# A change to a kernel

A Trainium2 kernel in raw Bass. Each change is traced through the code before it is run; then its result is given, and at the end why.

## The inputs

The reference program's inputs, by name, type and shape:

~~~text
L0_attn_x: float32 [4, 512, 256]
L0_attn_Wx: float32 [512, 256]
L0_attn_Wz: float32 [512, 256]
L0_attn_WB: float32 [8192, 256]
L0_attn_WC: float32 [8192, 256]
L0_attn_Wdt: float32 [64, 256]
L0_attn_Wlam: float32 [64, 256]
L0_attn_Wth: float32 [4096, 256]
L0_attn_A_log: float32 [64]
L0_attn_Bn_w: float32 [128]
L0_attn_Cn_w: float32 [128]
L0_attn_B_bias: float32 [64, 128]
L0_attn_C_bias: float32 [64, 128]
L0_attn_Wout: float32 [256, 512]
L0_ffn_Wr: float32 [64, 256]
L0_ffn_Wg: float32 [64, 256, 96]
L0_ffn_Wu: float32 [64, 256, 96]
L0_ffn_Wd: float32 [64, 96, 256]
~~~

## The kernel

This version passes the check below. Parts that the changes do not touch are left out, as marked.

~~~python
from contextlib import ExitStack
import numpy as np
import concourse.bass as bass
from concourse import mybir
F32 = mybir.dt.float32
F32R = mybir.dt.float32r
ALU = mybir.AluOpType
ACT = mybir.ActivationFunctionType
AX_X = mybir.AxisListType.X
P = 128
BATCH, SEQ, D = 4, 512, 256
KD = D // P
NE, NI, TOPK = 64, 96, 8
GE = 4
GT = GE * NI // P
NG = NE // GE
# ... lines 17 to 19 left out
TT = SEQ // P
LAG = 2
NH, HP, NS = 64, 8, 128
NP = NH // 2
CL = 64
NC = SEQ // CL
DIN = NH * HP
KI = DIN // P
UN = 4
PW = 2 * HP
ROWW = 2 * SEQ + NC
BCW, THW = 4 * KD * P, KD * P
# ... lines 32 to 34 left out
class Event:
    unit = 1
    def __init__(self, all_events, ctx, nc, name, ahead=0):
        self.sem, self.ahead = ctx.enter_context(nc.semaphore(name)), 1 + ahead
# ... lines 39 to 41 left out
    def wait(self, eng, count):
        if isinstance(count, int) and count + self.ahead <= 1:
            return
        eng.wait_ge(self.sem, count * self.unit + self.ahead)
    def hold(self, eng, count):
        self.wait(eng, count)
        eng.nop(nofuse=True)
    def mark(self, ins):
        ins.then_inc(self.sem, self.unit)
# ... lines 51 to 53 left out
    n, c, ins = len(pairs) * 3, 0, None
# ... lines 55 to 60 left out
def build(nc, x_in, w_ffn, w_router, w_bc, w_th, w_x, w_z, w_dtl, w_dth, a_log, w_out, bias_in, norm_w_in,
          sel_ffn_in, ident_in, cst_in, out):
    with ExitStack() as ctx:
        events = []
        def ev(name, ahead=0):
            return Event(events, ctx, nc, name, ahead)
# ... lines 67 to 70 left out
        bank = [ctx.enter_context(nc.psum_tensor(f"bank{i}", [P, SEQ], F32)) for i in range(8)]
        sb = sb_in(ctx)
        xT = sb("xT", [P, KD, SEQ])
# ... lines 74 to 80 stand in the diff
        ident = sb("ident", [P, P])
        wr_sb = sb("wr_sb", [P, KD, NE])
        CST = {}
        at_col = 0
        for n, w in (("shift_mask", SEQ), ("diag_mask", SEQ), ("last_row", 1), ("head_mask", 32 * (NC - 1)),
# ... lines 86 to 92 left out
        with ExitStack() as ffn_ctx:
            sb = sb_in(ffn_ctx)
            sel_raw = sb("sel_raw", [2 * GE, GT, P])
            lmax, wsum, wrec = sb("lmax", [P, TT]), sb("wsum", [P, TT]), sb("wrec", [P, TT])
            lg, ex, rest, wsel, comb = (sb(n, [P, TT, NE]) for n in ("lg", "ex", "rest", "wsel", "comb"))
            top = sb("top", [P, TT, TOPK])
# ... lines 99 to 103 left out
            sg, h1, hf = ([sb(f"{n}{i}", [P, SEQ]) for i in range(2)] for n in ("sg", "h1_", "hf"))
# ... lines 105 to 108 left out
        sb = sb_in(attn_ctx)
        xbc = [sb(f"xbc{i}", [P, 4, SEQ]) for i in range(4)]
        rot = [sb(f"rot{i}", [P, 4, SEQ]) for i in range(2)]
        tmp = sb("tmp", [P, 4, SEQ])
        sn, cs = ([sb(f"{n}{i}", [P, SEQ]) for i in range(2)] for n in ("sn", "cs"))
        ths, turns, rnd, nfr = (sb(n, [P, SEQ]) for n in ("ths", "turns", "rnd", "nfr"))
        sqt = sb("sqt", [P, 4, SEQ])
        sqs = sb("sqs", [P, 2, SEQ])
        btr = sb("btr", [P, 2, SEQ])
# ... lines 118 to 121 left out
        st_in = sb("st_in", [P, 32 * NC])
        st = sb("st", [P, 32 * NC])
        ysb = sb("ysb", [P, TT, DIN])
        decay_t = sb("decay_t", [P, NC, NP, 2])
        rows = sb("rows", [P, ROWW], F32R)
        rrow = sb("rrow", [P, 4, SEQ], F32R)
        wb_raw, th_raw = ([sb(f"{n}{i}", [P, w]) for i in range(2)] for n, w in (("wb_raw", BCW), ("th_raw", THW)))
        wb_hi, wb_lo = ([sb(f"{n}{i}", [P, BCW], F32R) for i in range(2)] for n in ("wb_hi", "wb_lo"))
        th_hi, th_lo = ([sb(f"{n}{i}", [P, THW], F32R) for i in range(2)] for n in ("th_hi", "th_lo"))
        wx_sb = xbc[3][:, 0:KD, :]
        wz_sb = xbc[0][:, 0:KD, :]
        wo_sb = xbc[0][:, KD:, :].rearrange("p a b -> p (a b)").rearrange("p (f m) -> p f m", f=KI)
        wdtl_sb, wdth_sb = sb("wdtl_sb", [P, KD, 2 * NH]), sb("wdth_sb", [P, KD, NH])
        neg_a = sb("neg_a", [NH, 1])
        bias = sb("bias", [P, NP, 4])
        norm_w = sb("norm_w", [P, 4])
        stdr = sb("stdr", [8, SEQ])
        rc_in, rc, rc_hi, rc_lo = sb("rc_in", [P, 32]), sb("rc", [P, 32]), sb("rc_hi", [P, 32], F32R), sb("rc_lo", [P, 32], F32R)
# ... lines 140 to 153 stand in the diff
        oml = tmp[:, 2, TT * NH:].rearrange("p (t n) -> p t n", t=TT)
        dlt = tmp[:, 3, 0:TT * NH].rearrange("p (t n) -> p t n", t=TT)
        coef = tmp[:, 3, TT * NH:].rearrange("p (t n) -> p t n", t=TT)
        hrow_hi = rows[0:NH, :]
        hrow_lo = rrow[0:NH, :, :].rearrange("p a b -> p (a b)")[:, 0:ROWW]
        silu_z = rot[0]
        gated = rot[1]
        row_dram = nc.dram_tensor("row_dram", [NP, 4, ROWW], F32R, kind="Internal").ap().bitcast(F32)
        rr_dram = [nc.dram_tensor(f"rr_dram{i}", [2, 8, SEQ], F32R, kind="Internal").ap().bitcast(F32) for i in range(2)]
# ... lines 163 to 165 left out
        e_init, e_phase = ev("e_init"), ev("e_phase")
        e_mean, e_xc, e_sq, e_var, e_std, e_rstd, e_xn, e_xh, e_xl = (
            ev(n) for n in "e_mean e_xc e_sq e_var e_std e_rstd e_xn e_xh e_xl".split())
        e_lg, e_sub, e_ex, e_chain, e_comb, e_ct, e_ch, e_cl = (
            ev(n) for n in "e_lg e_sub e_ex e_chain e_comb e_ct e_ch e_cl".split())
        e_hz = ev("e_hz")
        e_g, e_u, e_cb, e_down = ev("e_g"), ev("e_u"), ev("e_cb", 2 * GT), ev("e_down")
        e_silu, e_h1, e_h = ev("e_silu", 2), ev("e_h1", 2), ev("e_h", 2)
        e_hh, e_hl = ev("e_hh", LAG), ev("e_hl", LAG)
        e_wA, e_wP = ev("e_wA"), ev("e_wP")
        PHASES = 3
        def end_phase(e, n):
            e_phase.mark(e.drain())
            e_phase.hold(e, 5 * (n + 1))
        def ln_pe(e, r):
            for k in range(KD):
# ... lines 182 to 212 stand in the diff
                for k in range(KD):
# ... lines 214 to 219 stand in the diff
            e_ct.mark(ins)
        CHAIN = 9
        def router_dve(e, f):
            n = [0]
            def step(ins):
                e_chain.mark(ins)
                n[0] += 1
                e_chain.hold(e, f * CHAIN + n[0])
            logits = lgb[:, 0:TT * NE].rearrange("p (t n) -> p t n", t=TT)
            wide = lambda a: a[:, :].unsqueeze(2).to_broadcast([P, TT, NE])
            e_lg.wait(e, f + 1)
            step(e.tensor_reduce(lmax[:, :], logits, AX_X, ALU.max))
            e_sub.mark(e.tensor_tensor(lg[:, :, :], logits, wide(lmax), ALU.subtract))
            e_ex.hold(e, f + 1)
            for t in range(TT):
                ins = e.max(top[:, t, :], ex[:, t, :])
            step(ins)
            for t in range(TT):
                step(e.match_replace(rest[:, t, :], top[:, t, :], ex[:, t, :], -1.0))
            step(e.scalar_tensor_tensor(wsel[:, :, :], rest[:, :, :], 0.0, ex[:, :, :], ALU.is_lt, ALU.mult))
            step(e.tensor_reduce(wsum[:, :], wsel[:, :, :], AX_X, ALU.add))
# ... lines 241 to 251 stand in the diff
            e_ch.hold(e, f + 1)
            a_combw.mark(e.dma_start(comb_dram[:, 0, :], comb_h[:, :].bitcast(F32)))
            e_cl.hold(e, f + 1)
            a_combw.mark(e.dma_start(comb_dram[:, 1, :], comb_l[:, :].bitcast(F32)))
            a_combw.hold(e, 2 * (f + 1))
        DOWNS = NT + LAG
        SPLITS = NG * GT
        wg = lambda w, k, i: w[:, k * GT * P + i * P:k * GT * P + (i + 1) * P]
        wu = lambda w, k, i: wg(w, KD + k, i)
# ... lines 261 to 271 stand in the diff
                e.matmul(bank[m][:, :], zero_w[:, :], xh[:, 0, :], start=True, stop=False, skip_group_check=True)
            def down(i):
                for m in range(KD):
                    ins = split_matmul(e, bank[m][:, :],
# ... lines 276 to 289 stand in the diff
                                           for k in range(KD)], True, True))
                    e_h1.wait(e, T + 1 - 2)
# ... lines 292 to 297 stand in the diff
                    e_cb.mark(e.matmul(bank[6 + s][:, :], sel[:, i, :], comb_rows[g][:, :], start=True, stop=True))
                    e_hl.wait(e, T + 1 - LAG)
                    down((g * GT + i - LAG) % (2 * GT))
            each_group(e, f, group)
# ... lines 302 to 319 stand in the diff
                    if last and g:
                        continue
                    nx = 1 - g
                    a_wraw[nx].wait(e, f * (NG // 2) + it + 1 + g)
                    if i < 2:
                        e_u.wait(e, GT * G)
                    else:
                        e_down.wait(e, f * DOWNS + (it * 2 + g) * GT + LAG)
                    e_wA.mark(e.activation(piece(w_hi[nx], i), piece(w_raw[nx], i), ACT.Copy))
            each_group(e, f, group)
        def ffn_pool(e, f):
            def lo(s, i):
                e_wP.mark(e.tensor_tensor(piece(w_lo[s], i), piece(w_raw[s], i), piece(w_hi[s], i).bitcast(F32), ALU.subtract))
# ... lines 333 to 339 stand in the diff
                        lo(1 - g, i)
            each_group(e, f, group)
        def ffn_start_dve(e, f):
            for m in range(KD):
                for i in range(GT - LAG, GT):
                    e.memset(wd(w_hi[1], i, m).bitcast(F32), 0.0)
                    e.memset(wd(w_lo[1], i, m).bitcast(F32), 0.0)
            for sl in range(3 - LAG, 3):
                e.memset(h_hi[sl][:, :].bitcast(F32), 0.0)
# ... lines 349 to 361 stand in the diff
                    e_hh.wait(e, T + 1)
                    e_hl.mark(e.tensor_tensor(h_lo[(g * GT + i) % 3][:, :], hf[s][:, :],
                                              h_hi[(g * GT + i) % 3][:, :].bitcast(F32), ALU.subtract))
            each_group(e, f, group)
            e_down.wait(e, (f + 1) * DOWNS)
            for m in range(KD):
                e.scalar_tensor_tensor(xT[:, m, :], bank[m][:, :], 0.5, xT[:, m, :], ALU.mult, ALU.add)
        def ffn_load_sp(e, f):
# ... lines 370 to 376 stand in the diff
                a_comb[g].mark(e.dma_start(comb_rows[g][:, :].bitcast(F32), src.rearrange("n h t -> (n h) t")))
                if not last:
                    e_wP.wait(e, GT * (G + 1))
                    a_wraw[g].mark(e.dma_start(w_raw[g][:, :], w_ffn[bass.ds(n + 2, 1), :, :].rearrange("a p c -> (a p) c")))
            each_group(e, f, group)
        a_r1, a_r2, a_roww = arr("a_r1"), arr("a_r2"), arr("a_roww")
        a_rows, a_rr = [arr(f"a_rows{i}") for i in range(4)], [arr(f"a_rr{i}") for i in range(2)]
        a_wb, a_th = [arr(f"a_wb{i}") for i in range(2)], [arr(f"a_th{i}") for i in range(2)]
        a_aw, a_tw = arr("a_aw"), arr("a_tw")
        e_bA, e_bP, e_tA, e_tP = ev("e_bA"), ev("e_bP"), ev("e_tA"), ev("e_tP")
        e_th, e_dtb, e_ths, e_tu, e_cum = ev("e_th", 1), ev("e_dtb"), ev("e_ths"), ev("e_tu"), ev("e_cum")
        e_rnd, e_nfr, e_afr, e_cs = ev("e_rnd"), ev("e_nfr"), ev("e_afr"), ev("e_cs")
        e_rB, e_rC, e_aB, e_xb, e_xcc = ev("e_rB"), ev("e_rC", 2), ev("e_aB"), ev("e_xb"), ev("e_xcc")
        e_t, e_R, e_D, e_xw, e_xp = ev("e_t", 6), ev("e_R"), ev("e_D"), ev("e_xw"), ev("e_xp")
        e_G, e_M, e_bte, e_bt = ev("e_G"), ev("e_M", 1), ev("e_bte"), ev("e_bt", 4)
        e_S, e_sm, e_H, e_Y, e_yev = ev("e_S", 1), ev("e_sm"), ev("e_H", 2), ev("e_Y", 3), ev("e_yev")
        e_pj, e_X, e_sqs, e_ssm, e_sr = ev("e_pj", 4), ev("e_X", 2), ev("e_sqs", 2), ev("e_ssm", 2), ev("e_sr")
        e_rl, e_p1, e_p2, e_p3, e_p4, e_p5, e_pc = (ev(n) for n in "e_rl e_p1 e_p2 e_p3 e_p4 e_p5 e_pc".split())
        e_z, e_sz, e_yT, e_gt, e_o = (ev(n) for n in "e_z e_sz e_yT e_gt e_o".split())
        W = [bank[4], bank[5], bank[6], bank[7]]
        XBANK = [bank[0], bank[1]]
        SSB, YB = bank[2], bank[3]
# ... lines 399 to 405 stand in the diff
            for s in range(2):
                for t in range(TT):
                    for k in range(KD):
# ... lines 409 to 423 stand in the diff
            for s in range(2):
                ins = e.activation(lamk[:, s], tail_of(s), ACT.Sigmoid)
            e_p3.mark(ins)
# ... lines 427 to 465 stand in the diff
            e_pu.mark(ins)
            e_pu.wait(e, b + 1)
# ... lines 468 to 474 stand in the diff
            e_p6.mark(e.scalar_tensor_tensor(dth, W[0][0:NH, :], 0.0, sp_l[0:NH, 0, :], ALU.max, ALU.add))
            for s in range(2):
                ins = e.scalar_tensor_tensor(dtk[:, s], steps_of(s), 0.0, tok(sp_l, s + 1), ALU.max, ALU.add)
            step(ins)
            e_pc.wait(e, 6 * b + 6)
            step(e.tensor_copy(alpha0, alpha))
            step(e.memset(starts(alpha0), 0.0))
            step(e.tensor_tensor(alpha, alpha, alpha0, ALU.subtract))
            step(e.tensor_tensor_scan(dect, alpha0, alpha, 0.0, ALU.mult, ALU.add))
            e.tensor_copy(hrow[:, 0:SEQ], dth)
            e.tensor_copy(hrow[:, SEQ:2 * SEQ], alpha0)
# ... lines 486 to 513 stand in the diff
                src = src[:, :].bitcast(F32)
                for a in range(2):
                    r = slice(a * NP, (a + 1) * NP)
                    a_roww.mark(e.dma_start(row_dram[:, 2 * a + hl, 0:SEQ], src[r, 0:SEQ]))
                    a_roww.mark(e.dma_start(row_dram[:, 2 * a + hl, 2 * SEQ:ROWW], src[r, 2 * SEQ:ROWW]))
                    for kp in range(2):
                        dst = row_dram[:, 2 * kp + hl, SEQ + a * (SEQ // 2):SEQ + (a + 1) * (SEQ // 2)]
                        s4 = src[r, SEQ:2 * SEQ].rearrange("p (t k c) -> p t k c", t=TT, k=2)
                        a_roww.mark(e.dma_start(dst.rearrange("q (t c) -> q t c", t=TT), s4[:, :, kp, :]))
            a_roww.hold(e, 16 * (b + 1))
            for j in range(2):
                a_rows[j].mark(e.dma_start(rows[32 * j:32 * j + 4, :].bitcast(F32), row_dram[j]))
        def T_pe(e, m, j):
            e_tP.wait(e, m + 1)
            e_bt.wait(e, 2 * (m - 2))
            e_th.mark(split_matmul(e, W[2][:, :], [((pair_w(th_hi[j % 2], 0, k), pair_w(th_lo[j % 2], 0, k)), xpair[k])
# ... lines 530 to 532 left out
            e_dtb.mark(e.matmul(W[3][:, :], row_sel[r, :], rows[r, 0:SEQ], start=True, stop=True))
        def T_dve1(e, m, j):
            e_ths.wait(e, m + 1)
# ... lines 536 to 542 stand in the diff
            e_cum.wait(e, m + 1)
            e_nfr.mark(e.scalar_tensor_tensor(nfr[:, :], rnd[:, :], MAGIC, cum[:, :], ALU.subtract, ALU.subtract))
        def T_act1(e, m, j):
            e_th.wait(e, m + 1)
            e_tu.wait(e, m)
            e_ths.mark(e.activation(ths[:, :], W[2][:, :], ACT.Copy, scale=float(1 / (2 * np.pi))))
        def T_act2(e, m, j):
            e_cum.wait(e, m + 1)
            e_nfr.wait(e, m)
            e_rnd.mark(e.activation(rnd[:, :], cum[:, :], ACT.Identity, bias=magic[:, 0:1]))
        def T_act3(e, m, j):
# ... lines 554 to 556 left out
            e.activation(sn[j % 2][:, :], nfr[:, :], ACT.Sin, scale=-TWO_PI)
            e_afr.wait(e, m + 1)
            e_cs.mark(e.activation(cs[j % 2][:, :], afr[:, :], ACT.Sin, scale=-TWO_PI, bias=half_pi[:, 0:1]))
        def A_pe(e, m, j, parts=range(4)):
            if parts[0] == 0:
                e_bP.wait(e, m + 1)
            for i in parts:
                e_X.wait(e, 4 * m + i - 1)
                e_pj.mark(split_matmul(e, XBANK[i % 2][:, :],
                                       [((pair_w(wb_hi[j % 2], i, k), pair_w(wb_lo[j % 2], i, k)), xpair[k])
                                        for k in range(KD)], True, True))
        def ss_pe(e, m, j):
            if j % 2 == 0:
                e_sr.wait(e, m // 2 if isinstance(m, int) else m >> 1)
            for ty in range(2):
                e_sqs.wait(e, 2 * m + ty + 1)
                c = (j % 2) * 2 + ty
                e_ssm.mark(e.matmul(SSB[0:8, :], constant("one_hot")[:, 8 * c:8 * c + 8], sqs[:, ty, :],
                                    start=c == 0, stop=c == 3, skip_group_check=True))
        def A_act(e, m, j, parts=range(4)):
            if parts[0] == 0:
                e_t.wait(e, 2 * (m - 3))
            for i in parts:
                e_pj.wait(e, 4 * m + i + 1)
                e.activation(xbc[j % 4][:, i, :], XBANK[i % 2][:, :], ACT.Copy)
                if i % 2 == 0:
                    e_sqs.wait(e, 2 * (m - 1) + i // 2 + 1)
                e_X.mark(e.activation(sqt[:, i, :], XBANK[i % 2][:, :], ACT.Square))
# ... lines 585 to 593 left out
        def sb_act(e, m, j, cnt):
            a_wb[j % 2].wait(e, cnt)
            e_pj.wait(e, 4 * (m - 1))
            e_bA.mark(e.activation(wb_hi[j % 2][:, :], wb_raw[j % 2][:, :], ACT.Copy))
# ... lines 598 to 600 left out
        def st_act(e, m, j, cnt):
            a_th[j % 2].wait(e, cnt)
            e_th.wait(e, m - 1)
            e_tA.mark(e.activation(th_hi[j % 2][:, :], th_raw[j % 2][:, :], ACT.Copy))
# ... lines 605 to 607 left out
        def R_act(e, gm):
            e_ssm.wait(e, 4 * (gm + 1))
            a_r1.wait(e, gm)
            e_sr.mark(e.activation(stdr[:, :], SSB[0:8, :], ACT.Sqrt, scale=1.0 / NS, bias=eps_nm[0:8, 0:1]))
        def R_dve(e, gm):
            a_r1.wait(e, gm + 1)
            a_r2.wait(e, 2 * gm)
            e_rc.mark(e.reciprocal(rc[:, :], rc_in[:, :]))
            e_rc.wait(e, 2 * gm + 1)
            e_rc.mark(e.tensor_copy(rc_hi[:, :], rc[:, :]))
            e_rc.wait(e, 2 * gm + 2)
            e_rl.mark(e.tensor_tensor(rc_lo[:, :], rc[:, :], rc_hi[:, :].bitcast(F32), ALU.subtract))
        e_rc = ev("e_rc")
        def R_sp(e, gm, par, cnt):
            e_sr.hold(e, gm + 1)
            e_rl.hold(e, gm)
            a_r1.mark(e.dma_start(rc_in[:, :], stdr[:, :].rearrange("r (c w) -> r c w", w=32)))
            e_rl.hold(e, gm + 1)
            for hl, src in ((0, rc_hi), (1, rc_lo)):
                dst = rr_dram[par][hl].rearrange("r (c w) -> (r c) w", w=32)
                a_r2.mark(e.dma_start(dst, src[:, :].bitcast(F32)))
            a_r2.hold(e, 2 * (gm + 1))
            e_rC.hold(e, 2 * (gm - 1))
            for a in range(2):
                src = rr_dram[par].rearrange("h (g a) t -> a h g t", a=2)[a]
                a_rr[par].mark(e.dma_start(rrow[32 * par + 2 * a:32 * par + 2 * a + 2, :, :].bitcast(F32), src))
# ... lines 634 to 645 left out
        def F_dve1(e, n, j):
            e_X.wait(e, 4 * (n + 1))
            for ty, src, dst in ((0, e_rB, e_xb), (1, e_rC, e_xcc)):
                src.wait(e, n + 1)
# ... lines 650 to 663 left out
        def F_dve3(e, n, j, q, types):
            if types[0] == 0:
                e_xcc.wait(e, n + 1)
                e_cs.wait(e, n + 1)
# ... lines 668 to 684 left out
        def XP_pool(e, n, j, q):
            e_Y.wait(e, n - 3)
            mask = constant("chunk_mask").rearrange("p (c k d) -> p c k d", c=2 * TT, k=2)
            for dst, src in ((x1p, x1), (x2p, x2)):
                v = src[:, bass.ds(2 * q, 2) if not isinstance(q, int) else slice(2 * q, 2 * q + 2), :, :]
                v = v.rearrange("p a t d -> p (a t) d").unsqueeze(2).to_broadcast([P, 2 * TT, 2, HP])
                ins = e.tensor_tensor(dst[j % 4][:, :].rearrange("p (c k d) -> p c k d", c=2 * TT, k=2), v, mask, ALU.mult)
            e_xp.mark(ins)
# ... lines 693 to 781 left out
        def turn(eng, e, b, it, first, last):
            N, Q = b * NP + it * UN, it * UN
            NB = NP // UN
            for j in range(UN):
                n, q, p = N + j, Q + j, N + j - 1
                jp = (j - 1) % UN
                T = not (last and j == UN - 1)
# ... lines 789 to 793 left out
                if eng == "pe":
                    if SS:
                        ss_pe(e, n + 2, j)
                    if T:
                        a_rows[(j + 1) % 4].wait(e, b * NB + it + 1 + (j == 3))
# ... lines 799 to 849 left out
                elif eng == "dve":
# ... lines 851 to 861 left out
                    if RG:
                        R_dve(e, gm + 1)
# ... lines 864 to 866 left out
                elif eng == "sp":
                    if not (last and j >= 2):
                        e_S.hold(e, n - 1)
                        s = (j + 2) % 4
                        src = row_dram[q + 2] if isinstance(q, int) else row_dram[bass.ds(q + 2, 1)].rearrange("a r w -> (a r) w")
                        a_rows[s].mark(e.dma_start(rows[32 * s:32 * s + 4, :].bitcast(F32), src))
                    if not (last and j >= 1):
                        e_tP.hold(e, n + 2)
                        src = w_th[q + 3] if isinstance(q, int) else w_th[bass.ds(q + 3, 1)].rearrange("a p w -> (a p) w")
                        a_th[(j + 1) % 2].mark(e.dma_start(th_raw[(j + 1) % 2][:, :], src))
                    if not last:
                        e_bP.hold(e, n + 3)
                        src = w_bc[q + 4] if isinstance(q, int) else w_bc[bass.ds(q + 4, 1)].rearrange("a p w -> (a p) w")
                        a_wb[j % 2].mark(e.dma_start(wb_raw[j % 2][:, :], src))
                    if RG:
# ... lines 882 to 904 stand in the diff
                st_act(e, N + 1, 1, G + 1)
                A_act(e, N + 2, 2)
            elif eng == "pool":
# ... lines 908 to 931 stand in the diff
            turn(eng, e, b, NB - 1, False, True)
            if eng == "sp":
                e_t.hold(e, 2 * (N + NP - 3))
                a_tw.mark(e.dma_start(wz_sb, w_z))
                a_tw.mark(e.dma_start(wo_sb, w_out))
            p, j = N + NP - 1, UN - 1
# ... lines 938 to 943 left out
            elif eng == "dve":
                K_dve1(e, p, j)
                K_dve2(e, p, j)
                Y_dve(e, p, NP - UN, b * NB + NB - 1)
        def tail_pe(e, b):
            a_tw.wait(e, 2 * (b + 1))
            for f in range(KI):
                for k in range(KD):
                    ins = e.matmul(bank[4 + f][:, :], wz_sb[:, k, f * P:(f + 1) * P], xn[:, k, 0:SEQ], start=k == 0, stop=k == KD - 1)
                e_z.mark(ins)
            e_yev.wait(e, (b + 1) * (NP // UN))
# ... lines 955 to 963 left out
        def tail_act(e, b):
            e_Y.wait(e, (b + 1) * NP)
# ... lines 966 to 968 left out
        def tail_dve(e, b):
            for f in range(KI):
                e_sz.wait(e, KI * b + f + 1)
                e_yT.wait(e, KI * b + f + 1)
                e_gt.mark(e.tensor_tensor(gated[:, f, :], silu_z[:, f, :], bank[f][:, :], ALU.mult))
            for m in range(KD):
                e_o.wait(e, KD * b + m + 1)
                e.tensor_tensor(xT[:, m, :], xT[:, m, :], bank[4 + m][:, :], ALU.add)
# ... lines 977 to 982 left out
        def _(e):
# ... lines 984 to 986 left out
            with e.Fori(0, BATCH) as b:
                a_x.wait(e, b + 1)
                ln_pe(e, 3 * b)
                router_pe(e, 2 * b, 3 * b)
                e_xl.wait(e, KD * (3 * b + 1))
# ... lines 992 to 1001 stand in the diff
                ln_pe(e, 3 * b + 2)
                router_pe(e, 2 * b + 1, 3 * b + 2)
                e_xl.wait(e, KD * (3 * b + 3))
# ... lines 1005 to 1007 left out
        def _(e):
            give_ahead(e, 1)
            a_const.wait(e, NCONST)
            e.activation(sel[:, :, :], sel_raw[:, :, :], ACT.Copy)
# ... lines 1012 to 1028 stand in the diff
        @block.gpsimd
        def _(e):
            give_ahead(e, 2)
            e.memset(zero_w[:, :].bitcast(F32), 0.0)
            e.memset(mean_w[:, :], 1.0 / D)
            e.memset(xn[:, :, SEQ:], 0.0)
            e.memset(eps_nm[:, :], EPS_NORM)
            e.memset(magic[:, :], MAGIC)
            e.memset(half_pi[:, :], float(np.pi / 2))
            e_init.mark(e.memset(eps_ln[:, :], EPS_LN))
# ... lines 1039 to 1046 stand in the diff
                end_phase(e, PHASES * b + 2)
        @block.vector
        def _(e):
# ... lines 1050 to 1068 stand in the diff
        @block.sync
        def _(e):
            give_ahead(e, 4)
            a_const.mark(e.dma_start(sel_raw[:, :, :], sel_ffn_in))
            a_const.mark(e.dma_start(ident[:, :], ident_in))
# ... lines 1074 to 1076 left out
            with e.Fori(0, BATCH) as b:
                a_out.wait(e, b)
                a_x.mark(e.dma_start(xT[:, :, :], x_in[bass.ds(b, 1), :, :, :].rearrange("a p k t -> (a p) k t")))
                ffn_load_sp(e, 2 * b)
                router_sp(e, 2 * b)
# ... lines 1082 to 1087 stand in the diff
                ffn_load_sp(e, 2 * b + 1)
                router_sp(e, 2 * b + 1)
                ffn_sp(e, 2 * b + 1)
# ... lines 1091 to 1095 left out
def arrays_of(a):
    x = a["L0_attn_x"].transpose(0, 2, 1).reshape(BATCH, KD, P, SEQ).transpose(0, 2, 1, 3)
    groups = []
    for n in range(NG):
# ... lines 1100 to 1104 left out
    def tiles(w, eo):
        w = w.reshape(NP, 2, -1, eo, D).transpose(0, 3, 4, 1, 2).reshape(NP, eo, KD, P, P)
# ... lines 1107 to 1110 left out
    bias = np.concatenate([per_row(a["L0_attn_B_bias"]), per_row(a["L0_attn_C_bias"])], axis=2)
# ... lines 1112 to 1122 left out
    last = (p % CL == CL - 1).astype(np.float32)[:, None]
# ... lines 1124 to 1160 left out
~~~

## The check

Each version is built for the chip and then run in the instruction-level simulator with its race detector on. The run must end, and the outputs must be finite and agree with the reference within bounds. A version can fail by a data race, a semaphore race, a deadlock, NaN or inf, wrong values, a read of memory that it has not written, or a refusal by the build. The simulator fills memory that was never written with NaN and refuses most reads of bytes that still belong to an earlier tile. The race detector takes semaphore waits and drains, with what follows from them, as order. Queue order serves between TensorE's matmuls and transposes, except in the row-tile case below; on another engine it does not order a compute instruction's write after an earlier compute instruction's read, whatever the distance. It also counts as data races, when nothing orders them, two engines on one PSUM bank and 32-partition quadrant, reads included; two matmuls from different row tiles of one tiling mode into one bank and quadrant; and two Pool instructions in which different Q7 cores both read or both write the same 16 partitions, the cores being counted from each operand's start partition. A wait on an engine's compute instruction covers its earlier compute instructions. Most reads of SBUF or PSUM bytes last written under another tensor's name are refused, padding included.

## Change 1, to the kernel above

~~~diff
--- before.py
+++ after.py
@@ -74,7 +74,7 @@
         xn = sb("xn", [P, KD, SEQ + 2])
         xh, xl = sb("xh", [P, KD, SEQ], F32R), sb("xl", [P, KD, SEQ], F32R)
         xc, sq = sb("xc", [P, KD, SEQ]), sb("sq", [P, KD, SEQ])
-        std, rstd = sb("std", [P, SEQ]), sb("rstd", [P, SEQ])
+        std, rstd = sb("std", [P, TT]), sb("rstd", [P, TT])
         eps_ln, eps_nm, magic, half_pi = (sb(n, [P, 1]) for n in ("eps_ln", "eps_nm", "magic", "half_pi"))
         mean_w = sb("mean_w", [P, P])
         zero_w = sb("zero_w", [P, P], F32R)
@@ -140,14 +140,13 @@
         dks = [xc[:, i, :] for i in range(2)]
         m1, m2 = sq[:, 0, :], sq[:, 1, :]
         ytmp = sb("ytmp", [CL, SEQ])
-        ones = std[:, :]
-        cum = rstd
+        ones, cum = sb("ones", [P, SEQ]), sb("cum", [P, SEQ])
         afr = ths
         dth = rot[0][0:NH, 0, :]
         alpha = rot[0][0:NH, 1, :]
         alpha0 = rot[0][0:NH, 2, :]
         dect = rot[0][0:NH, 3, :]
-        hrow = sqt[0:NH, 0:3, :].rearrange("p a b -> p (a b)")[:, 0:ROWW]
+        hrow = rot[1][0:NH, 0:3, :].rearrange("p a b -> p (a b)")[:, 0:ROWW]
         dtk = tmp[:, 0, :].rearrange("p (s t n) -> p s t n", s=2, t=TT)
         lamk = tmp[:, 1, :].rearrange("p (s t n) -> p s t n", s=2, t=TT)
         gam = tmp[:, 2, 0:TT * NH].rearrange("p (t n) -> p t n", t=TT)
@@ -182,31 +181,39 @@
                 ins = e.matmul(bank[2][:, :], mean_w[:, :], xT[:, k, :], start=k == 0, stop=k == KD - 1)
             e_mean.mark(ins)
             e_sq.wait(e, r + 1)
-            for k in range(KD):
-                ins = e.matmul(bank[3][:, :], mean_w[:, :], sq[:, k, :], start=k == 0, stop=k == KD - 1)
+            for t in range(TT):
+                for k in range(KD):
+                    ins = e.matmul(bank[3][:, t:t + 1], sq[:, k, t * P:(t + 1) * P], mean_w[:, 0:1], start=k == 0, stop=k == KD - 1)
             e_var.mark(ins)
-        def ln_dve(e, r):
+            e_rstd.wait(e, r + 1)
+            for t in range(TT):
+                ins = e.matmul(bank[2][:, t * P:(t + 1) * P], rstd[:, t:t + 1].to_broadcast([P, P]), ident[:, :], start=True, stop=True)
+            e_rb.mark(ins)
+        e_rb = ev("e_rb")
+        def ln_dve(e, r, between):
             e_mean.wait(e, r + 1)
             for k in range(KD):
                 ins = e.tensor_tensor(xc[:, k, :], xT[:, k, :], bank[2][:, :], ALU.subtract)
             e_xc.mark(ins)
+            between()
             e_std.wait(e, r + 1)
             e_rstd.mark(e.reciprocal(rstd[:, :], std[:, :]))
-            e_rstd.wait(e, r + 1)
+            e_rb.wait(e, r + 1)
             for k in range(KD):
-                e_xn.mark(e.tensor_tensor(xn[:, k, 0:SEQ], xc[:, k, :], rstd[:, :], ALU.mult))
+                e_xn.mark(e.tensor_tensor(xn[:, k, 0:SEQ], xc[:, k, :], bank[2][:, :], ALU.mult))
             for k in range(KD):
                 e_xh.wait(e, KD * r + k + 1)
                 e_xl.mark(e.tensor_tensor(xl[:, k, :], xn[:, k, 0:SEQ], xh[:, k, :].bitcast(F32), ALU.subtract))
-        def ln_act(e, r):
+        def ln_act(e, r, between):
             e_xc.wait(e, r + 1)
             e_sq.mark(e.activation(sq[:, :, :], xc[:, :, :], ACT.Square))
             e_var.wait(e, r + 1)
-            e_std.mark(e.activation(std[:, :], bank[3][:, :], ACT.Sqrt, bias=eps_ln[:, 0:1]))
+            e_std.mark(e.activation(std[:, :], bank[3][:, 0:TT], ACT.Sqrt, bias=eps_ln[:, 0:1]))
+            between()
             for k in range(KD):
                 e_xn.wait(e, KD * r + k + 1)
                 e_xh.mark(e.activation(xh[:, k, :], xn[:, k, 0:SEQ], ACT.Copy))
-        lgb, ctb = bank[4], bank[5]
+        lgb, ctb = bank[6], bank[7]
         def router_pe(e, f, r):
             e_xn.wait(e, KD * (r + 1))
             for t in range(TT):
@@ -214,6 +221,7 @@
                     ins = e.matmul(lgb[:, t * NE:(t + 1) * NE], xn[:, k, t * P:(t + 1) * P], wr_sb[:, k, :],
                                    start=k == 0, stop=k == KD - 1)
             e_lg.mark(ins)
+        def comb_pe(e, f):
             e_comb.hold(e, f + 1)
             for t in range(TT):
                 ins = e.transpose(ctb[0:NE, t * P:(t + 1) * P], comb[:, t, :], ident[:, :])
@@ -241,11 +249,13 @@
             step(e.reciprocal(wrec[:, :], wsum[:, :]))
             assert n[0] == CHAIN
             e_comb.mark(e.tensor_tensor(comb[:, :, :], wsel[:, :, :], wide(wrec), ALU.mult))
+        def comb_dve(e, f):
             e_ch.wait(e, f + 1)
             e_cl.mark(e.tensor_tensor(comb_l[:, :], ctb[0:NE, :], comb_h[:, :].bitcast(F32), ALU.subtract))
         def router_act(e, f):
             e_sub.wait(e, f + 1)
             e_ex.mark(e.activation(ex[:, :, :], lg[:, :, :], ACT.Exp))
+        def comb_act(e, f):
             e_ct.wait(e, f + 1)
             e_ch.mark(e.activation(comb_h[:, :], ctb[0:NE, :], ACT.Copy))
         def router_sp(e, f):
@@ -261,11 +271,13 @@
         wd = lambda w, i, m: w[:, 2 * KD * GT * P + i * D + m * P:2 * KD * GT * P + i * D + (m + 1) * P]
         piece = lambda w, i: w[:, i * PIECE:(i + 1) * PIECE]
         def each_group(e, f, body):
-            with e.Fori(0, NG // 2 - 1) as it:
+            for g in range(2):
+                body(g, f * NG + g, 0, True, False)
+            with e.Fori(1, NG // 2 - 1) as it:
                 for g in range(2):
-                    body(g, f * NG + it * 2 + g, it, False)
+                    body(g, f * NG + it * 2 + g, it, False, False)
             for g in range(2):
-                body(g, f * NG + NG - 2 + g, NG // 2 - 1, True)
+                body(g, f * NG + NG - 2 + g, NG // 2 - 1, False, True)
         def ffn_pe(e, f):
             e_hz.wait(e, f + 1)
             for m in range(KD):
@@ -276,14 +288,10 @@
                                        [((wd(w_hi[i // GT], i % GT, m), wd(w_lo[i // GT], i % GT, m)),
                                          (h_hi[i % 3][:, :], h_lo[i % 3][:, :]))], False, False)
                 e_down.mark(ins)
-            def group(g, G, it, last):
-                for i in range(GT):
+            def group(g, G, it, first, last):
+                def gate_up(i):
                     T = G * GT + i
                     s = (g * GT + i) % 2
-                    if i == 0:
-                        e_wP.wait(e, GT * G + 2)
-                    if i == LAG:
-                        e_wP.wait(e, GT * G + 3)
                     e_silu.wait(e, T + 1 - 2)
                     e_g.mark(split_matmul(e, bank[2 + s][:, :],
                                           [((wg(w_hi[g], k, i), wg(w_lo[g], k, i)), (xh[:, k, :], xl[:, k, :]))
@@ -292,6 +300,22 @@
                     e_u.mark(split_matmul(e, bank[4 + s][:, :],
                                           [((wu(w_hi[g], k, i), wu(w_lo[g], k, i)), (xh[:, k, :], xl[:, k, :]))
                                            for k in range(KD)], True, True))
+                for i in range(GT):
+                    T = G * GT + i
+                    s = (g * GT + i) % 2
+                    if i == 0:
+                        e_wP.wait(e, GT * G + 2)
+                    if i == LAG:
+                        e_wP.wait(e, GT * G + 3)
+                    if first and g == 0:
+                        if i == 0:
+                            gate_up(0)
+                            gate_up(1)
+                            comb_pe(e, f)
+                        if i == 2:
+                            gate_up(2)
+                    else:
+                        gate_up(i)
                     if i == 0:
                         a_comb[g].wait(e, f * (NG // 2) + it + 1)
                     e_h.wait(e, T + 1 - 2)
@@ -302,18 +326,27 @@
             for j in range(LAG):
                 e_hl.wait(e, (f + 1) * NT - LAG + j + 1)
                 down(2 * GT - LAG + j)
-        def ffn_act(e, f):
+        def ffn_start_act(e, f):
             a_wraw[0].wait(e, f * (NG // 2) + 1)
             for i in range(GT):
                 e_wA.mark(e.activation(piece(w_hi[0], i), piece(w_raw[0], i), ACT.Copy))
-            def group(g, G, it, last):
+        def ffn_act(e, f):
+            def silu(T, s):
+                e_g.wait(e, T + 1)
+                e_h1.wait(e, T + 1 - 2)
+                e_silu.mark(e.activation(sg[s][:, :], bank[2 + s][:, :], ACT.Silu))
+            def group(g, G, it, first, last):
                 for i in range(GT):
                     T = G * GT + i
                     s = (g * GT + i) % 2
                     tau = (it * 2 + g) * GT + i
-                    e_g.wait(e, T + 1)
-                    e_h1.wait(e, T + 1 - 2)
-                    e_silu.mark(e.activation(sg[s][:, :], bank[2 + s][:, :], ACT.Silu))
+                    if first and g == 0 and i < 2:
+                        if i == 0:
+                            silu(T, 0)
+                            silu(T + 1, 1)
+                            comb_act(e, f)
+                    else:
+                        silu(T, s)
                     e_h.wait(e, T + 1)
                     e_down.wait(e, f * DOWNS + tau)
                     e_hh.mark(e.activation(h_hi[(g * GT + i) % 3][:, :], hf[s][:, :], ACT.Copy))
@@ -333,7 +366,7 @@
             for i in range(GT):
                 e_wA.wait(e, f * SPLITS + i + 1)
                 lo(0, i)
-            def group(g, G, it, last):
+            def group(g, G, it, first, last):
                 if not (last and g):
                     for i in range(GT):
                         e_wA.wait(e, GT * (G + 1) + i + 1)
@@ -349,13 +382,15 @@
                 ins = e.memset(h_lo[sl][:, :].bitcast(F32), 0.0)
             e_hz.mark(ins)
         def ffn_dve(e, f):
-            def group(g, G, it, last):
+            def group(g, G, it, first, last):
                 for i in range(GT):
                     T = G * GT + i
                     s = (g * GT + i) % 2
                     e_silu.wait(e, T + 1)
                     e_u.wait(e, T + 1)
                     e_h1.mark(e.tensor_tensor(h1[s][:, :], sg[s][:, :], bank[4 + s][:, :], ALU.mult))
+                    if first and g == 0 and i == 0:
+                        comb_dve(e, f)
                     e_cb.wait(e, T + 1)
                     e_h1.wait(e, T + 1)
                     e_h.mark(e.tensor_tensor(hf[s][:, :], h1[s][:, :], bank[6 + s][:, :], ALU.mult))
@@ -370,7 +405,7 @@
             for g in range(2):
                 a_wraw[g].mark(e.dma_start(w_raw[g][:, :], w_ffn[g]))
         def ffn_sp(e, f):
-            def group(g, G, it, last):
+            def group(g, G, it, first, last):
                 e_cb.wait(e, GT * (G - 1))
                 n = it * 2 + g
                 src = comb_dram[n * GE:(n + 1) * GE] if last else comb_dram[bass.ds(n * GE, GE), :, :]
@@ -399,7 +434,12 @@
         pair_w = lambda w, i, k: w[:, (i * KD + k) * P:(i * KD + k + 1) * P]
         xpair = [(xh[:, k, :], xl[:, k, :]) for k in range(KD)]
         y4 = lambda a: a.rearrange("p (k h d) -> p k h d", k=NC, h=2 * UN)
+        xbanks = [bank[3], W[3], W[0], W[1]]
         def prep_pe(e, b):
+            def inner(t):
+                for k in range(KD):
+                    ins = e.matmul(xbanks[t][:, :], xn[:, k, t * P:(t + 1) * P], wx_sb[:, k, :], start=k == 0, stop=k == KD - 1)
+                e_p2.mark(ins)
             a_aw.wait(e, 6 * (b + 1))
             for k in range(KD):
                 ins = e.matmul(W[0][0:NH, :], wdth_sb[:, k, :], xn[:, k, 0:SEQ], start=k == 0, stop=k == KD - 1)
@@ -409,15 +449,22 @@
                         ins = e.matmul(W[1 + s][:, t * P:(t + 1) * P], xn[:, k, t * P + s:(t + 1) * P + s], wdtl_sb[:, k, :],
                                        start=k == 0, stop=k == KD - 1)
             e_p1.mark(ins)
-            for t in range(TT):
-                for k in range(KD):
-                    ins = e.matmul(bank[t][:, :], xn[:, k, t * P:(t + 1) * P], wx_sb[:, k, :], start=k == 0, stop=k == KD - 1)
-            e_p2.mark(ins)
+            e_xl.wait(e, KD * (3 * b + 2))
+            A_pe(e, b * NP, 0)
+            inner(0)
+            inner(1)
+            A_pe(e, b * NP + 1, 1)
+            e_pd.wait(e, b * PREP_STEPS + 3)
+            inner(2)
+            inner(3)
+            ss_pe(e, b * NP, 0)
+            ss_pe(e, b * NP + 1, 1)
             e_p4.hold(e, b + 1)
             for k in range(NC):
-                ins = e.matmul(W[3][CL:P, k * CL:(k + 1) * CL], dect[:, k * CL:(k + 1) * CL], ident[0:NH, 0:NH],
+                ins = e.matmul(W[2][CL:P, k * CL:(k + 1) * CL], dect[:, k * CL:(k + 1) * CL], ident[0:NH, 0:NH],
                                start=True, stop=True)
             e_p5.mark(ins)
+            A_pe(e, b * NP + 2, 2)
         def prep_act(e, b):
             e_p1.wait(e, b + 1)
             parts = ((sp_e[0:NH, 0, :], W[0][0:NH, :]), (tok(sp_e, 1), steps_of(0)), (tok(sp_e, 2), steps_of(1)))
@@ -427,39 +474,45 @@
             for o, i in parts:
                 ins = e.activation(o, i, ACT.Abs)
             e_pc.mark(ins)
+            A_act(e, b * NP, 0, [0])
             e_pc.wait(e, 6 * b + 1)
             e.activation(hm(sp_e), hm(sp_e), ACT.Exp, scale=-1.0)
             e_pc.mark(e.activation(tm(sp_e), tm(sp_e), ACT.Exp, scale=-1.0))
+            e_pc.mark(e.activation(neg_a[:, :], neg_a[:, :], ACT.Exp))
+            A_act(e, b * NP, 0, [1])
+            e_pc.wait(e, 6 * b + 3)
+            e_pc.mark(e.activation(neg_a[:, :], neg_a[:, :], ACT.Copy, scale=-1.0))
             e_pu.wait(e, b + 1)
             e.activation(hm(sp_l), hm(sp_u), ACT.Ln)
             e_pc.mark(e.activation(tm(sp_l), tm(sp_u), ACT.Ln))
-            e_pc.mark(e.activation(neg_a[:, :], neg_a[:, :], ACT.Exp))
-            e_pc.wait(e, 6 * b + 4)
-            e_pc.mark(e.activation(neg_a[:, :], neg_a[:, :], ACT.Copy, scale=-1.0))
+            A_act(e, b * NP, 0, [2, 3])
+            sb_act(e, b * NP + 2, 0, b * (NP // 2) + 2)
             e_pc.wait(e, 6 * b + 5)
             e_p6.wait(e, b + 1)
             e_pc.mark(e.activation(alpha, dth, ACT.Exp, scale=neg_a[:, 0:1]))
+            A_act(e, b * NP + 1, 1, [0, 1])
             e_p4.wait(e, b + 1)
-            e_p3.mark(e.activation(hrow_hi[:, :], hrow, ACT.Copy))
+            e_p3.mark(e.activation(hrow_hi, hrow, ACT.Copy))
+            A_act(e, b * NP + 1, 1, [2, 3])
             e_p5.wait(e, b + 1)
-            src = W[3][CL:P, :].rearrange("p (k a q) -> p k q a", k=NC, a=2)
+            src = W[2][CL:P, :].rearrange("p (k a q) -> p k q a", k=NC, a=2)
             e_p3.mark(e.activation(decay_t[CL:P, :, :, :], src, ACT.Copy))
+        PREP_STEPS = 10
         e_pd, e_pu, e_p6 = ev("e_pd"), ev("e_pu"), ev("e_p6")
-        sp_e, sp_u, sp_l = sqt[:, 0:2, :], sqt[:, 2:4, :], xbc[1][:, 0:2, :]
+        sp_e, sp_u, sp_l = rot[1][:, 0:2, :], rot[1][:, 2:4, :], btr
         hm, tm = (lambda a: a[0:NH, 0, :]), (lambda a: a[:, 1, :])
         tok = lambda a, s: a[:, 1, (s - 1) * TT * NH:s * TT * NH].rearrange("p (t n) -> p t n", t=TT)
         steps_of = lambda s: W[1 + s][:, :].rearrange("p (t n) -> p t n", t=TT)[:, :, 0:NH]
         tail_of = lambda s: W[1 + s][:, :].rearrange("p (t n) -> p t n", t=TT)[:, :, NH:]
         def prep_dve(e, b):
             n = [0]
-            STEPS = 10
             def step(ins):
                 e_pd.mark(ins)
                 n[0] += 1
-                e_pd.wait(e, b * STEPS + n[0])
+                e_pd.wait(e, b * PREP_STEPS + n[0])
             starts = lambda a: a.rearrange("p (k c) -> p k c", k=NC)[:, :, 0:1]
             e.memset(st_in[:, :], 0.0)
-            e.memset(ones, 1.0)
+            e.memset(ones[:, :], 1.0)
             e_pc.wait(e, 6 * b + 2)
             for part in (hm, tm):
                 ins = e.tensor_scalar(part(sp_u), part(sp_e), 1.0, None, ALU.add)
@@ -468,7 +521,7 @@
             for part in (hm, tm):
                 ins = e.scalar_tensor_tensor(part(sp_e), part(sp_u), 1.0, part(sp_e), ALU.subtract, ALU.subtract)
             step(ins)
-            e_pc.wait(e, 6 * b + 3)
+            e_pc.wait(e, 6 * b + 5)
             for part in (hm, tm):
                 ins = e.tensor_tensor(part(sp_l), part(sp_l), part(sp_e), ALU.subtract)
             step(ins)
@@ -486,28 +539,39 @@
             e.memset(hrow[:, 2 * SEQ:2 * SEQ + 1], 0.0)
             ends = dect.rearrange("p (k c) -> p k c", k=NC)[:, 0:NC - 1, CL - 1]
             e_p4.mark(e.tensor_copy(hrow[:, 2 * SEQ + 1:ROWW], ends))
-            e_p3.wait(e, 3 * b + 1)
+            e_p3.wait(e, 3 * b + 2)
+            e_p4b.mark(e.tensor_tensor(hrow_lo, hrow, hrow_hi.bitcast(F32), ALU.subtract))
             e.tensor_tensor(gam, lamk[:, 0], dtk[:, 0], ALU.mult)
             step(e.tensor_scalar(oml, lamk[:, 1], -1.0, 1.0, ALU.mult, ALU.add))
             step(e.tensor_tensor(dlt, oml, dtk[:, 1], ALU.mult))
             step(e.tensor_tensor(coef, gam, dlt, ALU.add))
-            assert n[0] == STEPS
-            e_p2.wait(e, b + 1)
+            assert n[0] == PREP_STEPS
             wide = lambda a, t: a[:, t, :].unsqueeze(2).to_broadcast([P, NH, HP])
             for t in range(TT):
-                src = bank[t][:, :].rearrange("p (n d) -> p n d", n=NH)
+                e_p2.wait(e, TT * b + t + 1)
+                src = xbanks[t][:, :].rearrange("p (n d) -> p n d", n=NH)
                 e.tensor_tensor(x1[:, :, t, :], src, wide(coef, t), ALU.mult)
                 ins = e.tensor_tensor(x2[:, :, t, :], src, wide(gam, t), ALU.mult)
-            e_p3.wait(e, 3 * b + 2)
-            e_p4b.mark(e.tensor_tensor(hrow_lo[:, :], hrow, hrow_hi[:, :].bitcast(F32), ALU.subtract))
+            e_x12.mark(ins)
+        e_x12 = ev("e_x12")
         e_p4b = ev("e_p4b")
         def attn_load_sp(e, b):
+            for s in range(2):
+                a_th[s].mark(e.dma_start(th_raw[s][:, :], w_th[s]))
+                a_wb[s].mark(e.dma_start(wb_raw[s][:, :], w_bc[s]))
             for dst, src in ((wx_sb, w_x), (wdtl_sb, w_dtl), (wdth_sb, w_dth),
                              (bias, bias_in), (norm_w, norm_w_in), (neg_a, a_log)):
                 a_aw.mark(e.dma_start(dst[:], src))
-            for s in range(2):
-                a_th[s].mark(e.dma_start(th_raw[s][:, :], w_th[s]))
-                a_wb[s].mark(e.dma_start(wb_raw[s][:, :], w_bc[s]))
+        def early_sp(e, b):
+            e_tP.hold(e, b * NP + 1)
+            a_th[0].mark(e.dma_start(th_raw[0][:, :], w_th[2]))
+            for i in range(2):
+                e_bP.hold(e, b * NP + 1 + i)
+                a_wb[i].mark(e.dma_start(wb_raw[i][:, :], w_bc[2 + i]))
+        def attn_start_act(e, b):
+            st_act(e, b * NP, 0, b * (NP // 2) + 1)
+            sb_act(e, b * NP, 0, b * (NP // 2) + 1)
+            sb_act(e, b * NP + 1, 1, b * (NP // 2) + 1)
         def prep_sp(e, b):
             for hl, src, evt in ((0, hrow_hi, (e_p3, 3 * b + 2)), (1, hrow_lo, (e_p4b, b + 1))):
                 evt[0].hold(e, evt[1])
@@ -536,7 +600,7 @@
             e_dtb.wait(e, m + 1)
             e_tu.mark(e.tensor_tensor(turns[:, :], ths[:, :], W[3][:, :], ALU.mult))
             e_tu.wait(e, m + 1)
-            e_cum.mark(e.tensor_tensor_scan(cum[:, :], ones, turns[:, :], 0.0, ALU.mult, ALU.add))
+            e_cum.mark(e.tensor_tensor_scan(cum[:, :], ones[:, :], turns[:, :], 0.0, ALU.mult, ALU.add))
         def T_dve2(e, m, j):
             e_rnd.wait(e, m + 1)
             e_cs.wait(e, m)
@@ -882,23 +946,15 @@
                         R_sp(e, gm + 1, (j // 2 + 1) % 2, b * NB + it + 1)
         def pairs(eng, e, b):
             N, NB = b * NP, NP // UN
+            G = b * (NP // 2)
             if eng == "pe":
+                e_p3.wait(e, 3 * b + 3)
+                e_x12.wait(e, b + 1)
                 a_rows[0].wait(e, b * NB + 1)
                 T_pe(e, N, 0)
-                for m in range(2):
-                    A_pe(e, N + m, m)
-                    ss_pe(e, N + m, m)
-                A_pe(e, N + 2, 2)
             elif eng == "act":
-                G = b * (NP // 2)
-                st_act(e, N, 0, G + 1)
-                sb_act(e, N, 0, G + 1)
-                sb_act(e, N + 1, 1, G + 1)
                 T_act1(e, N, 0)
                 T_act2(e, N, 0)
-                A_act(e, N, 0)
-                sb_act(e, N + 2, 0, G + 2)
-                A_act(e, N + 1, 1)
                 R_act(e, G)
                 T_act3(e, N, 0)
                 sb_act(e, N + 3, 1, G + 2)
@@ -908,24 +964,20 @@
                 st_pool(e, N, 0)
                 sb_pool(e, N, 0)
                 sb_pool(e, N + 1, 1)
-                XP_pool(e, N, 0, 0)
                 A_pool(e, N)
                 sb_pool(e, N + 2, 0)
                 A_pool(e, N + 1)
+                e_x12.wait(e, b + 1)
+                XP_pool(e, N, 0, 0)
                 sb_pool(e, N + 3, 1)
                 st_pool(e, N + 1, 1)
                 A_pool(e, N + 2)
             elif eng == "dve":
                 T_dve1(e, N, 0)
                 T_dve2(e, N, 0)
-                R_dve(e, b * (NP // 2))
+                R_dve(e, G)
             elif eng == "sp":
-                e_tP.hold(e, N + 1)
-                a_th[0].mark(e.dma_start(th_raw[0][:, :], w_th[2]))
-                for i in range(2):
-                    e_bP.hold(e, N + 1 + i)
-                    a_wb[i].mark(e.dma_start(wb_raw[i][:, :], w_bc[2 + i]))
-                R_sp(e, b * (NP // 2), 0, b * NB + 1)
+                R_sp(e, G, 0, b * NB + 1)
             turn(eng, e, b, 0, True, False)
             with e.Fori(1, NB - 1) as it:
                 turn(eng, e, b, it, False, False)
@@ -992,10 +1044,8 @@
                 ffn_pe(e, 2 * b)
                 end_phase(e, PHASES * b)
                 ln_pe(e, 3 * b + 1)
-                e_xl.wait(e, KD * (3 * b + 2))
+                e_xn.wait(e, KD * (3 * b + 2))
                 prep_pe(e, b)
-                e_p3.wait(e, 3 * b + 3)
-                e_p4b.wait(e, b + 1)
                 pairs("pe", e, b)
                 tail_pe(e, b)
                 end_phase(e, PHASES * b + 1)
@@ -1012,17 +1062,16 @@
             e_init.mark(e.activation(row_sel[:, :], constant("row_sel"), ACT.Copy))
             e_init.wait(e, 3)
             with e.Fori(0, BATCH) as b:
-                ln_act(e, 3 * b)
+                ln_act(e, 3 * b, lambda: ffn_start_act(e, 2 * b))
                 router_act(e, 2 * b)
                 ffn_act(e, 2 * b)
                 end_phase(e, PHASES * b)
-                ln_act(e, 3 * b + 1)
+                ln_act(e, 3 * b + 1, lambda: attn_start_act(e, b))
                 prep_act(e, b)
-                e_p4b.wait(e, b + 1)
                 pairs("act", e, b)
                 tail_act(e, b)
                 end_phase(e, PHASES * b + 1)
-                ln_act(e, 3 * b + 2)
+                ln_act(e, 3 * b + 2, lambda: ffn_start_act(e, 2 * b + 1))
                 router_act(e, 2 * b + 1)
                 ffn_act(e, 2 * b + 1)
                 end_phase(e, PHASES * b + 2)
@@ -1039,8 +1088,6 @@
             with e.Fori(0, BATCH) as b:
                 ffn_pool(e, 2 * b)
                 end_phase(e, PHASES * b)
-                e_p3.wait(e, 3 * b + 3)
-                e_p4b.wait(e, b + 1)
                 pairs("pool", e, b)
                 end_phase(e, PHASES * b + 1)
                 ffn_pool(e, 2 * b + 1)
@@ -1050,19 +1097,17 @@
             give_ahead(e, 3)
             e_init.mark(e.memset(top[:, :, :], 0.0))
             with e.Fori(0, BATCH) as b:
-                ln_dve(e, 3 * b)
-                ffn_start_dve(e, 2 * b)
+                ln_dve(e, 3 * b, lambda: ffn_start_dve(e, 2 * b))
                 router_dve(e, 2 * b)
                 ffn_dve(e, 2 * b)
                 end_phase(e, PHASES * b)
-                ln_dve(e, 3 * b + 1)
+                ln_dve(e, 3 * b + 1, lambda: None)
                 a_aw.wait(e, 6 * (b + 1))
                 prep_dve(e, b)
                 pairs("dve", e, b)
                 tail_dve(e, b)
                 end_phase(e, PHASES * b + 1)
-                ln_dve(e, 3 * b + 2)
-                ffn_start_dve(e, 2 * b + 1)
+                ln_dve(e, 3 * b + 2, lambda: ffn_start_dve(e, 2 * b + 1))
                 router_dve(e, 2 * b + 1)
                 ffn_dve(e, 2 * b + 1)
                 end_phase(e, PHASES * b + 2)
@@ -1082,6 +1127,7 @@
                 ffn_sp(e, 2 * b)
                 end_phase(e, PHASES * b)
                 attn_load_sp(e, b)
+                early_sp(e, b)
                 prep_sp(e, b)
                 pairs("sp", e, b)
                 end_phase(e, PHASES * b + 1)
~~~

### Trace

1. Hunks in order.
 - std, rstd shrink to [P,TT]. ones, cum become own tensors; hrow moves from sqt to rot[1].
 - LN: variance goes to bank[3] columns 0..3. A new e_rb matmul spreads rstd into bank[2]. `between` callbacks are added on DVE and ACT.
 - lgb, ctb move to banks 6, 7; comb_pe, comb_dve, comb_act are split off.
 - each_group peels its first trip; gate_up and silu run ahead by one; ffn_start_act is split off.
 - prep: xbanks are banks 3, 7, 4, 5; A_pe, ss_pe, A_act and sb_act calls move in; dect output goes to W[2]; sp_* move to rot[1] and btr; e_x12, early_sp and attn_start_act are new.
 - pairs: the moved calls leave it. Main bodies are re-wired and several e_p3/e_p4b waits go.

2. Events. `wait_ge(self.sem, count * self.unit + self.ahead)` with `self.ahead = 1 + ahead`, and a skip when `count + self.ahead <= 1`. For ahead 0, count 0 is a skip, so the base is 1. For e_X (ahead 2) the first A_pe waits count -1, value 2, under a base of 3. So wait(count) asks for that many real marks. give_ahead's body is left out, but F_dve1's `e_X.wait(e, 4 * (n + 1))` and A_act's `e_pj.wait(e, 4 * m + i + 1)` agree with this reading.

3. LN. `bank[3][:, t:t + 1]` is sq-block transposed times 1/D: the variance per token on partitions. Could start=True of t=1 spoil column 0? The Trainium skill's page on PSUM says only bits are cleared, not data, and group t=0 has already ended, so it holds. The broadcast matmul gives out[m,n] = rstd[n], as needed. It overwrites bank[2] after `e_rstd.wait(e, r + 1)`, and the DVE mark covers the earlier xc reads of bank[2]. xn waits e_rb and has one PSUM input. Closed.

4. `between` on DVE: memsets of w_hi[1], w_lo[1], h_hi and h_lo follow the previous end_phase. On ACT, w_hi[0] needs only a_wraw[0]. Neither feeds back into the LN chain. Closed.

5. FFN first trip. PE: gate_up(0), gate_up(1) on banks 2 to 5, then comb_pe on bank 7. GT = 3. `e_wP.wait(e, GT * G + 2)` stands before both gate_ups. ACT: silu 0, silu 1 (e_h1 count T, met before), then comb_act on e_ct. DVE: h1(0), then comb_dve on e_ch. SP: e_ch, e_cl, then the comb DMA; PE then passes a_comb. No cycle: comb_pe needs only e_comb, from router_dve, which needs e_lg, issued before. cb writes to banks 6 and 7 follow a_comb, which follows the lgb and ctb reads. Closed.

6. prep_dve counts. Steps: sp_e 1, sp_l 2, dtk 3, alpha0 4, memset 5, subtract 6, scan 7, oml 8, dlt 9, coef 10, equal to PREP_STEPS. PE's e_pd wait for 3 covers DVE reads of W[0], W[1], W[2]; ACT's Abs and Sigmoid reads come before e_pc 2, which DVE waited on. So inner(2), inner(3) and the dect matmuls may overwrite. e_pc order is now Abs 1, Exp 2, neg_a 3 and 4, Ln 5, alpha 6; the waits 6b+3, 6b+5 and 6b+6 match.

7. Storage in prep. hrow over sp_e/sp_u in rot[1]: written after step 7, past the ACT Ln (e_pc 5) and the DVE reads. sp_l in btr is written by Ln before it is read. xbc[1] and sqt are thereby free for the early A_act. By raw sizes SBUF grows by 32 bytes (4096 in, 4064 out).

8. Does the moved A_pe work cycle? Take b = 0, N = 0. A_pe waits `e_X.wait(e, 4 * m + i - 1)` for each i.
 - A_pe(0): counts -1, 0, 1, 2. ACT gives 1 at A_act(0,[0]) and 2 at A_act(0,[1]); both need only e_p1 and earlier marks. PE passes, then inner(0), inner(1).
 - A_pe(1): counts 3, 4, 5, 6. Marks 3 and 4 come from A_act(0,[2,3]) after e_pu; 5 and 6 from A_act(1,[0,1]) after alpha, which needs e_p6 from DVE. DVE needs nothing later of PE. sb_act(2) needs e_pj 4 and the second wb[0] load, which early_sp issues after e_bP 1. PE passes.
 - ss_pe(0), ss_pe(1): need Pool's A_pool(0), A_pool(1), hence X marks up to 8. ACT reaches A_act(1,[2,3]) after e_p4, which DVE gives with nothing later of PE. Passes.
 - dect matmuls after e_p4, then e_p5.

9. A_pe(2) is the last line of prep_pe: `A_pe(e, b * NP + 2, 2)`, all four parts. Counts: i=0 needs 7, i=1 needs 8, i=2 needs 9, i=3 needs 10. prep_act contains A_act for pairs 0 and 1 only, that is 8 marks. The 9th comes from A_act(2), which on ACT stays in pairs: `A_act(e, N + 2, 2)`.

10. What precedes that line on ACT? After decay_t, pairs begins with `T_act1(e, N, 0)`, whose first line is `e_th.wait(e, m + 1)`: one real e_th mark for N = 0. The only printed mark of e_th is in T_pe. In pairs, PE runs `T_pe(e, N, 0)` after prep_pe has returned. So PE at A_pe(2), i=2, waits for e_X 9; ACT at T_act1 waits for e_th 1, which lies behind PE's wait.

11. Can anything else supply either? e_X is marked only in A_act, on ACT's in-order stream, and e_th only on PE's. Might e_X's ahead of 2 cover the missing mark? It is already spent as the base: were two marks spare, A_pe would refill an XBANK before A_act evacuated it. In the version before, `T_pe(e, N, 0)` stood ahead of all A_pe calls, so ACT passed T_act1 and reached A_act(2). The move reversed that order for the third pair.

12. Other places. T_pe waits e_p3 3b+3 and e_x12, covering W[2] and W[3]. DVE's later writes of rot and tmp sit behind e_ths, which follows e_x12 and a_rows. The bodies of A_pool, sb_pool and F_dve are partly left out; nothing printed there unblocks PE.

13. Weighing: the LN, FFN and most prep orderings close. The cycle of steps 9 and 10 holds on every schedule, in the first batch, with no earlier race found. The forecast is a hang: PE in A_pe(2) on e_X, ACT in T_act1 on e_th.

Verdict before the run: it deadlocks (chance of passing: 4 in 100).

### Result

The version deadlocked.

~~~text
DeadlockException: Deadlock detected!
simulate(): machine quiescent with 19 timeline(s) still parked — deadlock:
  Core 0: ACT waits for PE, PE waits for ACT.
  The program has branches, so an instruction said to be still to come may never run.
  Core 0: ACT is stuck at I-4088 (EventSemaphore, just before kernel.py:612): e_th (Sem159) is 2 and must be >= 3. PE I-942 (Matmult, kernel.py:57) would add 1, but comes 23 instructions after I-901, where PE is stuck; 11 more instructions would add to it.
  Core 0: PE is stuck at I-901 (Matmult, kern
~~~

## Trying a fix

Steps 9 and 10 found this fault. ACT at I-4088 wants e_th (Sem159) at 3, its base 2 plus the first T_pe mark; PE, parked at I-901, likely in A_pe for the third pair, has that mark 23 instructions ahead. The message is cut at PE. A repair must issue T_pe before that call.

~~~diff
--- before.py
+++ after.py
@@ -465,5 +465,4 @@
                                start=True, stop=True)
             e_p5.mark(ins)
-            A_pe(e, b * NP + 2, 2)
         def prep_act(e, b):
             e_p1.wait(e, b + 1)
@@ -953,4 +952,5 @@
                 a_rows[0].wait(e, b * NB + 1)
                 T_pe(e, N, 0)
+                A_pe(e, N + 2, 2)
             elif eng == "act":
                 T_act1(e, N, 0)
~~~

With T_pe first, ACT passes T_act1 and reaches A_act for the third pair, whose marks 9 and 10 let A_pe finish. The e_pj and e_X counts stay as they were, and the early work for pairs 0 and 1 stays in prep. sb_act for N + 3 needs only e_pj 8, which PE has marked. The remaining risk is a race that the hang hid, in the shared rot, btr or bank storage, partly behind left-out lines. A pass is more likely than not. Chance of passing: 77 in 100.

The patched version passed the check.

The pass confirms the cycle and its cure; the patched version was not run on a chip. The patch gives up issuing any of the third pair's `A_pe` in prep, though by the printed counts parts 0 and 1 could stay there (not run). "A repair must issue T_pe before that call" is false: moving `A_act(e, N + 2, 2)` ahead of `T_act1(e, N, 0)` would also open this circle (the Pool bodies it leans on are left out). "needs only e_pj 8" is false: `sb_act` also has `a_wb[j % 2].wait(e, cnt)`.

## Why change 1 failed

The deciding rule comes from the code: each engine takes its stream in order, and the two waits close a circle. In the passing kernel `T_pe(e, N, 0)` preceded every `A_pe`, so ACT got past T_act1. A chip would hang too (not run); the Trainium skill's page on hangs lists an unsatisfiable set of semaphore waits as a cause.

The trace in hindsight. The forecast was right and for the real cause. Steps 9 and 10 decided it, and recounted, both hold.

Step 8 is false where it says of A_act(0,[0]) and A_act(0,[1]) "both need only e_p1 and earlier marks": `e_pj.wait(e, 4 * m + i + 1)` also asks for e_pj 1 and 2, which PE marks after e_p1. PE gives them on counts -1 and 0, so the conclusion stands.

Step 2 rested on the left-out body of give_ahead; the message's value for e_th agrees with its reading. Step 12 leaned partly on left-out bodies. The failing run did not reach the race questions of later turns; the patched version ran to its end and no race was reported in it.

To carry over. When a producer's call is hoisted past another on one engine, count the marks its waits need and check that the consumer supplying them is not still queued behind a wait on the call that was overtaken.
